# A change to a kernel

A Trainium2 kernel in raw Bass. Each change is traced through the code before it is run; then its result is given, and at the end why.

## The inputs

From the reference program:

~~~python
kernel_name = 'mk_adaln_attn_ffn_d1_seqx_r4_ac83b5'
~~~

The reference program's inputs, by name, type and shape:

~~~text
x: float32 [2, 1024, 256]
cond_8: float32 [2, 8]
L0_cond_W_base: float32 [256, 256]
L0_cond_b_base: float32 [256]
L0_cond_As: float32 [8, 16, 256]
L0_cond_Bs: float32 [8, 256, 16]
L0_attn_in_proj_w: float32 [1024, 256]
L0_attn_out_proj_w: float32 [256, 512]
L0_attn_conv_w_f: float32 [512, 4]
L0_attn_conv_b_f: float32 [512]
L0_attn_x_proj_w_f: float32 [48, 512]
L0_attn_dt_proj_w_f: float32 [512, 16]
L0_attn_dt_proj_b_f: float32 [512]
L0_attn_A_log_f: float32 [512, 16]
L0_attn_D_f: float32 [512]
L0_attn_conv_w_r: float32 [512, 4]
L0_attn_conv_b_r: float32 [512]
L0_attn_x_proj_w_r: float32 [48, 512]
L0_attn_dt_proj_w_r: float32 [512, 16]
L0_attn_dt_proj_b_r: float32 [512]
L0_attn_A_log_r: float32 [512, 16]
L0_attn_D_r: float32 [512]
L0_cond2_weight: float32 [8, 256, 256]
L0_cond2_mask: float32 [256, 256]
L0_cond2_bias: float32 [256]
L0_ffn_Wg: float32 [256, 8]
L0_ffn_bg: float32 [8]
L0_ffn_W1: float32 [8, 256, 1024]
L0_ffn_W2: float32 [8, 1024, 256]
L0_ffn_W3: float32 [8, 256, 1024]
~~~

## The kernel

This version passes the check below. Parts that the changes do not touch are left out, as marked.

~~~python
from contextlib import ExitStack
import numpy as np
import concourse.bass as bass
from concourse import mybir
F = mybir.dt.float32
I32 = mybir.dt.int32
U32 = mybir.dt.uint32
ALU = mybir.AluOpType
ACT = mybir.ActivationFunctionType
AX = mybir.AxisListType
NB, T, C = 2, 1024, 256
DI, NS, RK, KC = 512, 16, 16, 4
XD = RK + 2 * NS
E, H = 8, 1024
NTT = NB * T // 128
NT = (2 * NB * T + E * 127) // 128
PAD = KC - 1
NQ, NA = 2 * NB, 2 * NTT
TPB = T // 128
SL, TH = 64, T // 2
NU = NQ * SL
OWN_EVERY, OWN_AT = 6, 3
NR, ND, NH, NP, KD, LAG, NW = 3, 3, 3, 3, 6, 2, 3
def at(q, s):
    return q * SL + s
STEP_AT = {1: (0, 0, 1)}
CONV_AT, XD_AT = {}, {}
CONV_FROM, ROWS_FROM = [14, 2, 14], [38, 28, 38]
for q_ in range(NQ):
    STEP_AT |= {at(q_, 12 + 8 * w): (q_, 1, w) for w in range(2)}
    if q_ + 1 < NQ:
        STEP_AT |= {at(q_, 44 + 12 * w): (q_ + 1, 0, w) for w in range(2)}
        CONV_AT |= {at(q_, CONV_FROM[q_] + 3 * g): (q_ + 1, g // 2, g % 2) for g in range(8)}
        XD_AT |= {at(q_, ROWS_FROM[q_] + 2 * h): (q_ + 1, h) for h in range(2)}
WB_AT = {6 * b + g // 2: (b, g) for b in range(NB) for g in range(0, E, 2)}
X1_AT = {41: 0, 43: 1}
IN_AT = {45 + 2 * k: (k // 2, k % 2) for k in range(8)}
GATE_AT = {at(1, 34): (0, 1, 0), at(1, 36): (0, 1, 1), at(1, 38): (0, 1, 2), at(1, 40): (0, 1, 3),
           at(2, 1): (0, 0, 0), at(2, 4): (0, 0, 1), at(2, 6): (0, 0, 2), at(2, 8): (0, 0, 3),
           at(3, 18): (1, 1, 0), at(3, 22): (1, 1, 1), at(3, 33): (1, 1, 2), at(3, 35): (1, 1, 3),
           at(3, 57): (1, 0, 0), at(3, 59): (1, 0, 1), at(3, 61): (1, 0, 2), at(3, 63): (1, 0, 3)}
GATES = list(GATE_AT.values())
YG_AT = {g + 3: x for g, x in GATE_AT.items() if g + 3 < NU - 1}
XT_AT = {at(1, 47): (0, 1), at(2, 15): (0, 0), at(3, 42): (1, 1), at(3, 63): (1, 0)}
AHEAD = 8
XT_NO = {(0, 1): 2, (0, 0): 3, (1, 1): 4, (1, 0): 5}
OUT_AT = {at(1, 45): (0, 1, 0), at(1, 46): (0, 1, 1), at(2, 12): (0, 0, 0), at(2, 13): (0, 0, 1),
          at(3, 40): (1, 1, 0), at(3, 41): (1, 1, 1)}
TILE_AT = {at(1, 50): (0, 4), at(1, 54): (0, 5), at(1, 59): (0, 6), at(1, 63): (0, 7),
           at(2, 42): (0, 0), at(2, 46): (0, 1), at(2, 50): (0, 2), at(2, 54): (0, 3),
           at(3, 45): (1, 4), at(3, 48): (1, 5), at(3, 51): (1, 6), at(3, 54): (1, 7)}
TILES = list(TILE_AT.values()) + [(1, i) for i in range(4)]
TILE_NO = {x: k for k, x in enumerate(TILES)}
ROUTE = ["ed", "idx", "oh0", "oh1", "mm", "dn", "rc", "wt", "tot"] + [f"cs{e}" for e in range(E)] + [
    "cf", "tli", "sh", "tl", "tend", "tst", "cmp", "eif", "eid", "bse", "pa0", "pa1", "pa2",
    "pt0", "pos0", "pt1", "pos1", "posi", "lo", "hi", "lof", "hif", "hit", "rhs", "hot0", "hot1", "hot2", "hot3",
    "inv", "tokf", "des0", "des1", "tok", "des"]
RT = {name: k + 1 for k, name in enumerate(ROUTE)}
def build(nc, d, out):
    ctx = ExitStack()
    with ctx:
        def sb(name, shape, dt=F):
            return ctx.enter_context(nc.sbuf_tensor(name, shape, dt))
        def sem(name):
            return ctx.enter_context(nc.semaphore("s_" + name))
        class Arena:
            def __init__(self, tensor):
                self.tensor, self.at = tensor, 0
# ... lines 69 to 76 left out
        Y = [ctx.enter_context(nc.psum_tensor(f"ps_y{j}", [128, TH], F)) for j in range(2)]
        DU = ctx.enter_context(nc.psum_tensor("ps_du", [128, TH], F))
        U = ctx.enter_context(nc.psum_tensor("ps_u", [128, TH], F))
        DE = [ctx.enter_context(nc.psum_tensor(f"ps_de{k}", [128, TH], F)) for k in range(2)]
        P2 = [ctx.enter_context(nc.psum_tensor(f"ps{i}", [128, 512], F)) for i in range(2)]
        PS = Y + [DU, U] + DE + P2
        X_dram = nc.dram_tensor("X_scratch", (NB * T, C), F, kind="Internal").ap()
        bc_dram = nc.dram_tensor("bc_scratch", (NB * 2, 2 * NS, T), F, kind="Internal").ap()
        arena = sb("arena", [128, 42 * T + 8 * PAD])
        am = Arena(arena)
        X = [am.view(2, T) for _ in range(NB)]
        xp = am.view(4, T + 2 * PAD)
        xc = [am.view(4, T) for _ in range(2)]
        dt, ya = am.view(KD, TH), am.view(4, T)
        sc1, cdiag = am.view(2, TH), am.view(2, 4, 128)
# ... lines 92 to 100 left out
        wmT = sb("wmT", [128, NB, 2, C])
# ... lines 102 to 108 left out
        dtb = sb("dtb", [128, 2, 4])
# ... lines 110 to 124 left out
        HB = [slice(0, 512), slice(512, 1024)]
# ... lines 126 to 151 left out
        l_xi = [sem(f"l_xi{k}") for k in range(3)]
        l_add = sem("l_add")
        W0, W1, WX = 4 * 16, 12 * 16, 2 * 16
        full = [sem(f"full{p}") for p in range(8)]
        freed = [sem(f"freed{p}") for p in range(8)]
        dv_bss, pe_wm, dv_wm, dv_An, ac_A, gp_dz, gp_pad = (sem(n) for n in ("bss", "pwm", "wm", "An", "A", "dz", "pad"))
        ac_cv0, dv_cv, ac_xc, ac_cd, ac_sp, dv_dt = (sem(n) for n in ("cv0", "cv", "xc", "cd", "sp", "dt"))
        ac_dA, dv_du, gp_du, dv_u, gp_u, dv_sA, dv_sB, ac_hl, gp_hc, pe_y = (
            sem(n) for n in ("dA", "du", "gdu", "u", "gu_", "sA", "sB", "hl", "hc", "y"))
        dv_hc, dv_hl = sem("dhc"), sem("dhl")
        ac_dgD, pe_D, ac_ev, dv_fl = (sem(n) for n in ("dgD", "D", "ev", "fl"))
        ac_dgw, pe_wb, ac_z = (sem(n) for n in ("dgw", "pwb", "z"))
        ac_X, ac_XT, pe_lg, dv_mx = (sem(n) for n in ("X", "XT", "lg", "mx"))
# ... lines 165 to 167 left out
        def whole(t):
            return t[tuple(slice(None) for _ in t.shape)]
        def unit(i):
            q, s = divmod(i, SL)
            return q, s // 32, s // 16 % 2, s % 16
        def width_at(q, th, m):
            return (8 * q + 4 * th + m) % KD
        def own(i):
            return i % OWN_EVERY == OWN_AT
        def owned(i):
            return (i - OWN_AT) // OWN_EVERY + 1
        def cols_of(q, th):
            return slice(th * TH, th * TH + TH) if q % 2 == 0 else slice(T - th * TH - TH, T - th * TH)
        def nth_sum(q, th, m):
            return 8 * (q // 2) + 4 * th + m + 1
        def has_x(e, q, m, h):
            if q == 0:
                e.wait_ge(ac_xc, m + 1)
            else:
                is_read(e, ("cv", q, m, 1 - h if q % 2 else h))
        def tile_buffers(b, i):
            if (b, i // 4) != (1, 0):
                return i % 2, stg[:, i % 2, 0, :], stg[:, i % 2, 1, :], stg[:, i % 2, 2, :]
            sX, sB, sT = (xc[0][:, i, w * C:w * C + C] for w in range(3))
            return 2 + i, sX, sB, sT
        place, turns, taken, early_turns = {}, [0] * 8, [0] * 8, []
        def is_full(e, name):
            p, k = place[name]
            e.wait_ge(full[p], k)
            return p
        def is_read(e, name):
            p, k = place[name]
            e.wait_ge(freed[p], k)
        blk = ctx.enter_context(nc.Block())
        @blk.tensor
        def _(e):
            def take(name, banks):
                p = min(banks, key=lambda c: taken[c])
                taken[p] = len(place) + 1
                if turns[p]:
                    e.wait_ge(freed[p], turns[p])
                turns[p] += 1
                place[name] = (p, turns[p])
                return p
            def is_free(name):
                p, k = place[name]
                e.wait_ge(freed[p], k)
            early, both_side = [0, 1, 2, 3, 6, 7], [6, 7]
            def x1(b, h, banks):
                if b:
                    e.wait_ge(l_x, 16)
                got = [take(("x1", b, m, h), banks) for m in range(2)]
                for m, p in enumerate(got):
                    for k in range(2):
                        t = e.matmul(PS[p][:, :], wmT[:, b, k, m * 128:m * 128 + 128], X[b][:, k, HB[h]],
                                     start=(k == 0), stop=(k == 1))
                    t.then_inc(full[p], 1)
            def in_proj(b, m, h, banks):
                for hh_ in range(2):
                    for mm_ in range(2):
                        is_free(("x1", b, mm_, hh_))
                p = take(("in", b, m, h), banks)
                for k in range(2):
                    t = e.matmul(PS[p][:, :], ipT[:, k, m * 128:m * 128 + 128], X[b][:, k, HB[h]],
                                 start=(k == 0), stop=(k == 1))
                t.then_inc(full[p], 1)
            def x_rows(q, h, banks, ks=(0, 1, 2, 3)):
                if ks[0] == 0:
                    take(("xd", q, h), banks)
                p = place["xd", q, h][0]
                for k in ks:
                    has_x(e, q, k, h)
                    t = e.matmul(PS[p][0:XD, :], xpT[:, q % 2, k, :], xc[q % 2][:, k, HB[h]], start=(k == 0),
                                 stop=(k == 3))
                if ks[-1] == 3:
                    t.then_inc(full[p], 1)
            def conv(q, m, h, ks, banks):
                if ks[0] == 0:
                    for half in range(2):
                        is_free(("in", q // 2, m, half))
                    e.wait_ge(ac_cd, 4 * (q - 1) + m + 1)
                    take(("cv", q, m, h), banks)
                p = place["cv", q, m, h][0]
                for k in ks:
                    f = (2 * PAD - k if q % 2 else k) + h * 512
                    t = e.matmul(PS[p][:, :], cdiag[:, m % 2, k, :], xp[:, m, f:f + 512], start=(k == 0),
                                 stop=(k == KC - 1))
                if ks[-1] == KC - 1:
                    t.then_inc(full[p], 1)
            def step_width(q, th, m, banks):
                is_free(("xd", q, th))
                p = take(("dt", q, th, m), banks)
                e.matmul(PS[p][:, :], dtT[:, q % 2, m * 128:m * 128 + 128], xd[0:RK, HB[th]], start=True,
                         stop=True).then_inc(full[p], 1)
            def second_weight(b, g):
                if (b, g) == (0, 0):
                    e.wait_ge(l_w2c, 32)
                if g == 0:
                    take(("wb", b), [7])
                p = place["wb", b][0]
                e.wait_ge(ac_dgw, b * E + g + 1)
                t = e.matmul(PS[p][:, :], diag[:, g % 2, :], ya[:, g // 2, (g % 2) * 512:(g % 2) * 512 + 512],
                             start=(g == 0), stop=(g == E - 1))
                t.then_inc(full[p] if g == E - 1 else pe_wb, 1)
# ... lines 272 to 277 left out
            def out_block(b, h, mo, banks):
                p = take(("o", b, h, mo), banks)
                for k in range(4):
                    is_free(("z", b, h, k))
                    t = e.matmul(PS[p][:, :], opT[:, k, mo * 128:mo * 128 + 128], ya[:, k, HB[h]],
                                 start=(k == 0), stop=(k == 3))
                t.then_inc(full[p], 1)
            def tile(b, i, banks):
                cols = slice(i * 128, i * 128 + 128)
                for m in range(2):
                    is_free(("o", b, i // 4, m))
                if (b, i) == (0, 4):
                    is_free(("wb", NB - 1))
                p = take(("x2", b, i), banks)
                for k in range(2):
                    e.matmul(PS[p][:, 0:C], X[b][:, k, cols], wbot[:, b, k, :], start=(k == 0), stop=False)
                e.matmul(PS[p][:, 0:C], ones_r, bias2, start=False, stop=True)
                for k in range(2):
                    t = e.transpose(PS[p][:, C + k * 128:C + k * 128 + 128], X[b][:, k, cols], ident[:, :])
                t.then_inc(full[p], 1)
            def tile_T(b, i, banks):
                sX = tile_buffers(b, i)[1]
                e.wait_ge(ac_X, TILE_NO[b, i] + 1)
                p = take(("XT", b, i), banks)
                for k in range(2):
                    t = e.transpose(PS[p][:, k * 128:k * 128 + 128], sX[:, k * 128:k * 128 + 128], ident[:, :])
                t.then_inc(full[p], 1)
            def tile_lg(b, i):
                sT, p = tile_buffers(b, i)[3], place["XT", b, i][0]
                e.wait_ge(ac_XT, TILE_NO[b, i] + 1)
                for k in range(2):
                    e.matmul(PS[p][:, 0:E], sT[:, k * 128:k * 128 + 128], wg[:, k, :], start=(k == 0), stop=False)
                e.matmul(PS[p][:, 0:E], ones_r, bgr, start=False, stop=True).then_inc(pe_lg, 1)
            def add(i):
                q, th, pr, n = unit(i)
                for j in range(2):
                    m = 2 * pr + j
                    if n == 0:
                        if i >= 16:
                            qe, the, pre, _ = unit(i - 16)
                            e.wait_ge(dv_fl if qe % 2 else ac_ev, nth_sum(qe, the, 2 * pre + j))
                        e.wait_ge(ac_dgD, i // 16 * 2 + j + 1)
                        has_x(e, q, m, th)
                        e.matmul(Y[j][:, :], diag[:, 2 + j, :], xc[q % 2][:, m, HB[th]], start=True,
                                 stop=False).then_inc(pe_D, 1)
                e.wait_ge(gp_hc, i + 1)
                if own(i):
                    e.wait_ge(dv_hc, owned(i))
                for j in range(2):
                    t = e.matmul(Y[j][:, :], ident[:, :], hc[:, i % NP, j, :], start=False, stop=(n == 15))
                t.then_inc(pe_y, 1)
# ... lines 329 to 332 left out
                    t = e.matmul(PS[b][:, k * C:(k + 1) * C], asm[:, k * 128:k * 128 + 128], bss[:, b, :],
                                 start=True, stop=True)
                t.then_inc(pe_wm, 1)
            e.wait_ge(dv_wm, NB)
            e.wait_ge(l_x0, WX)
            for h in range(2):
                x1(0, h, early)
            e.wait_ge(l_ip, 16)
            for m in range(4):
                for h in range(2):
                    in_proj(0, m, h, early)
            e.wait_ge(l_w, W1)
            for h in range(2):
# ... lines 346 to 349 left out
            for m in range(2):
                step_width(0, 0, m, early)
            early_turns.extend(turns)
            taken[:] = [0] * 8
            for p in range(2):
                e.wait_ge(freed[p], turns[p])
            for i in range(NU + LAG):
                if i >= LAG:
                    add(i - LAG)
                if i >= NU:
                    continue
                tiles_on = any(g - 4 <= i <= g + 4 for g in TILE_AT)
                side = [6] if i < 14 or tiles_on else both_side
                for w in range(2):
                    if i - w in STEP_AT:
                        q, th, pr = STEP_AT[i - w]
                        step_width(q, th, 2 * pr + w, side)
                if i in CONV_AT:
                    conv(*CONV_AT[i], (0, 1), side)
                if i - 1 in CONV_AT:
                    conv(*CONV_AT[i - 1], (2, 3), side)
                if i in XD_AT:
                    x_rows(*XD_AT[i], side)
                if i - 1 in WB_AT:
                    b, g = WB_AT[i - 1]
                    second_weight(b, g)
                    second_weight(b, g + 1)
                if i in X1_AT:
                    x1(1, X1_AT[i], side)
                if i in IN_AT:
                    in_proj(1, *IN_AT[i], side)
                if i in GATE_AT:
                    gate(*GATE_AT[i], side)
                if i in OUT_AT:
                    out_block(*OUT_AT[i], side)
                if i in TILE_AT:
                    tile(*TILE_AT[i], side)
                if i - 2 in TILE_AT:
                    tile_T(*TILE_AT[i - 2], [7])
                if i - 4 in TILE_AT:
                    tile_lg(*TILE_AT[i - 4])
            e.wait_ge(dv_fl, 8 * NB - 2)
            e.wait_ge(dv_sB, NU)
            every = [2, 3, 4, 5, 6, 7, 0, 1]
            for mo in range(2):
                out_block(1, 0, mo, every)
            e.wait_ge(dv_fl, 8 * NB)
            for i in range(4):
# ... lines 398 to 402 left out
            for p in range(8):
                e.wait_ge(freed[p], turns[p])
            def warm(n):
                for _ in range(n):
                    e.matmul(PS[5][:, :], ident[:, :], opT[:, 0:2, :].rearrange("p k o -> p (k o)"), start=True,
                             stop=True)
# ... lines 409 to 465 left out
        def _(e):
            def x1(b, h):
                for m in range(2):
                    p = is_full(e, ("x1", b, m, h))
                    if m == 0:
                        is_full(e, ("x1", b, 1, h))
                    e.activation(X[b][:, m, HB[h]], PS[p][:, :], ACT.Identity, bias=bb[:, m:m + 1]).then_inc(freed[p], 1)
            def in_proj(b, m, h):
                p = is_full(e, ("in", b, m, h))
                if b:
                    for half in range(2):
                        is_full(e, ("cv", 1, m, half))
                e.activation(xp[:, m, PAD + h * 512:PAD + h * 512 + 512], PS[p][:, :], ACT.Copy).then_inc(freed[p], 1)
            def first_conv(m):
                for h in range(2):
                    is_read(e, ("in", 0, m, h))
                e.activation(xc[0][:, m, :], xp[:, m, 0:T], ACT.Identity, bias=cb[:, 0, m:m + 1],
                             scale=cw[:, 0, m, 0:1]).then_inc(ac_cv0, 1)
            def first_silu(m):
                e.wait_ge(dv_cv, 3 * (m + 1))
                e.activation(xc[0][:, m, :], xc[0][:, m, :], ACT.Silu).then_inc(ac_xc, 1)
            def conv_diag(q, m):
                if m >= 2 or q >= 2:
                    is_full(e, ("cv", q, m - 2, 1) if m >= 2 else ("cv", q - 1, m + 2, 1))
                for k in range(KC):
                    t = e.activation(cdiag[:, m % 2, k, :], ident[:, :], ACT.Copy, scale=cw[:, q % 2, m, k:k + 1])
                t.then_inc(ac_cd, 1)
            def silu(q, m, h):
                p = is_full(e, ("cv", q, m, h))
                if q >= 2:
                    e.wait_ge(pe_D, 8 * (q - 1))
                    e.wait_ge(dv_du, 4 * (q - 1))
                    e.wait_ge(gp_du, 4 * (q - 1))
                x = PS[p][:, ::-1] if q % 2 else PS[p][:, :]
                e.activation(xc[q % 2][:, m, HB[1 - h if q % 2 else h]], x, ACT.Silu,
                             bias=cb[:, q % 2, m:m + 1]).then_inc(freed[p], 1)
            def x_rows(q, h):
                p = is_full(e, ("xd", q, h))
                if q:
                    e.wait_ge(l_bc, 16 * q)
                    for m in range(4):
                        is_full(e, ("dt", q - 1, 1, m))
                e.activation(xd[:, HB[h]], PS[p][0:XD, :], ACT.Copy).then_inc(freed[p], 1)
            def step_width(q, th, m):
                k = 8 * q + 4 * th + m
                if k >= KD:
                    e.wait_ge(ac_dA, 16 * ((k - KD) // 2) + 16)
                    e.wait_ge(gp_du if m % 2 else dv_du, (k - KD) // 2 + 1)
                p = is_full(e, ("dt", q, th, m))
                w = dt[:, width_at(q, th, m), :]
                e.activation(w, PS[p][:, :], ACT.Identity, bias=dtb[:, q % 2, m:m + 1]).then_inc(freed[p], 1)
                is_read(e, ("dt", q, th, m))
                if k >= 2:
                    e.wait_ge(dv_dt, k - 1)
                e.activation(sc1[:, m % 2, :], w, ACT.Abs).then_inc(ac_sp, 1)
            def step_exp(q, th, pr):
                for j in range(2):
                    e.wait_ge(ac_sp, 6 * (4 * q + 2 * th + pr) + 1 + j)
                    e.activation(sc1[:, j, :], sc1[:, j, :], ACT.Exp, scale=-1.0).then_inc(ac_sp, 1)
            def step_ln(q, th, pr):
                for j in range(2):
                    e.wait_ge(ac_sp, 6 * (4 * q + 2 * th + pr) + 3 + j)
                    e.activation(sc1[:, j, :], sc1[:, j, :], ACT.Ln, bias=1.0).then_inc(ac_sp, 1)
            def second_weight(b, g):
                k = b * E + g
                if g >= 2:
                    e.wait_ge(pe_wb, b * (E - 1) + g - 1)
                elif b:
                    is_full(e, ("wb", 0))
                e.activation(diag[:, g % 2, :], ident[:, :], ACT.Copy, scale=condb[:, b, g:g + 1]).then_inc(ac_dgw, 1)
            def gate(b, h, m):
                p = is_full(e, ("z", b, h, m))
                e.activation(PS[p][:, :], PS[p][:, :], ACT.Silu).then_inc(ac_z, 1)
            def decay(i):
                q, th, pr, n = unit(i)
                if n == 0:
                    e.wait_ge(dv_dt, 8 * q + 4 * th + 2 * pr + 2)
                for j in (1, 0):
                    m = 2 * pr + j
                    if j and i >= 2:
                        e.wait_ge(dv_sA, i - 1)
                    if not j and i >= ND:
                        e.wait_ge(dv_sB, i - ND + 1)
                    t = e.activation(DE[i % 2][:, :] if j else dA[:, i % ND, :], dt[:, width_at(q, th, m), :], ACT.Exp,
                                     scale=An[:, q % 2, m, n:n + 1])
                t.then_inc(ac_dA, 1)
                if n == 0:
                    for j in range(2):
                        if i >= 16:
                            e.wait_ge(pe_D, i // 16 * 2 + j - 1)
                        e.activation(diag[:, 2 + j, :], ident[:, :], ACT.Copy,
                                     scale=Dd[:, q % 2, 2 * pr + j:2 * pr + j + 1]).then_inc(ac_dgD, 1)
            def keep_last(i):
                q, th, pr, n = unit(i)
                e.wait_ge(dv_sB, i + 1)
                j = 1 if own(i) else 0
                e.activation(hlast[:, 2 * pr + j:2 * pr + 2, n], hh[:, i % NH, j:2, TH - 1], ACT.Copy).then_inc(ac_hl, 1)
            def evac(i):
                q, th, pr, n = unit(i)
                e.wait_ge(pe_y, i + 1)
                if q == 0 and th == 0:
                    is_full(e, ("wb", NB - 1))
                elif q:
                    for mo in range(2):
                        is_full(e, ("o", q // 2 - 1, 0, mo))
                for j in range(2):
                    e.activation(ya[:, 2 * pr + j, HB[th]], Y[j][:, :], ACT.Copy).then_inc(ac_ev, 1)
            def tile(b, i):
                st, sX, sB, sT = tile_buffers(b, i)
                p = is_full(e, ("x2", b, i))
                if st < 2 and TILE_NO[b, i] >= 2:
                    e.wait_ge(l_st[st], 32 * (TILE_NO[b, i] // 2))
                e.activation(sX, PS[p][:, 0:C], ACT.Copy).then_inc(ac_X, 1)
            def tile_T(b, i):
                st, sX, sB, sT = tile_buffers(b, i)
                p = is_full(e, ("XT", b, i))
                if st < 2 and TILE_NO[b, i] >= 2:
                    e.wait_ge(pe_lg, TILE_NO[b, i] - 1)
                e.activation(sT, PS[p][:, 0:C], ACT.Copy).then_inc(ac_XT, 1)
            e.wait_ge(l_w, W1)
            e.activation(An[:, :, :, :], Al[:, :, :, :], ACT.Exp).then_inc(ac_A, 1)
            e.wait_ge(l_x0, WX)
            for h in range(2):
# ... lines 589 to 603 left out
            e.wait_ge(dv_An, 1)
            for i in range(NU + LAG):
                if i < NU:
                    decay(i)
                if i >= 2 and unit(i - 2)[1] == 0:
                    keep_last(i - 2)
                if i >= LAG and (i - LAG) % 16 == 15 and unit(i - LAG)[0] % 2 == 0:
                    evac(i - LAG)
                if i >= NU:
                    continue
                for w in range(2):
                    if i - 1 - w in STEP_AT:
                        q, th, pr = STEP_AT[i - 1 - w]
                        step_width(q, th, 2 * pr + w)
                if i - 3 in STEP_AT:
                    step_exp(*STEP_AT[i - 3])
                if i - 4 in STEP_AT:
                    step_ln(*STEP_AT[i - 4])
                if i + 2 in CONV_AT and CONV_AT[i + 2][2] == 0:
                    conv_diag(*CONV_AT[i + 2][:2])
                if i - 2 in CONV_AT:
                    silu(*CONV_AT[i - 2])
                if i - 1 in XD_AT:
                    x_rows(*XD_AT[i - 1])
                if i in WB_AT:
                    b, g = WB_AT[i]
                    second_weight(b, g)
                    second_weight(b, g + 1)
                if i - 1 in X1_AT:
                    x1(1, X1_AT[i - 1])
                if i - 1 in IN_AT:
                    in_proj(1, *IN_AT[i - 1])
                if i - 1 in GATE_AT:
                    gate(*GATE_AT[i - 1])
                if i - 1 in TILE_AT:
                    tile(*TILE_AT[i - 1])
# ... lines 640 to 646 left out
            e.wait_ge(dv_rt, RT["ed"])
            e.activation(ed, ed, ACT.Exp).then_inc(ac_ex, 1)
            def xT(i):
                e.wait_ge(pe_tx, i + 1)
# ... lines 651 to 673 left out
        def _(e):
            def first_conv(m, k):
                if k == 1:
                    e.wait_ge(ac_cv0, m + 1)
                else:
                    e.wait_ge(dv_cv, 3 * m + k - 1)
                acc = xc[0][:, m, :]
                e.scalar_tensor_tensor(acc, xp[:, m, k:k + T], cw[:, 0, m, k:k + 1], acc, ALU.mult,
                                       ALU.add).then_inc(dv_cv, 1)
            def step_width(q, th, m):
                k = 8 * q + 4 * th + m
                e.wait_ge(ac_sp, 6 * (k // 2) + 5 + k % 2)
                w = dt[:, width_at(q, th, m), :]
                e.scalar_tensor_tensor(w, w, 0.0, sc1[:, m % 2, :], ALU.max, ALU.add).then_inc(dv_dt, 1)
            def second_weights(b):
                p = is_full(e, ("wb", b))
                e.tensor_tensor(wbot[:, b, :, :].rearrange("p k o -> p (k o)"), X[1][:, 0, 0:512], PS[p][:, :],
                                ALU.mult).then_inc(freed[p], 1)
            def du(i):
                q, th, pr, n = unit(i)
                e.wait_ge(dv_dt, 8 * q + 4 * th + 2 * pr + 1)
                has_x(e, q, 2 * pr, th)
                if i:
                    e.wait_ge(dv_u, i)
                e.tensor_tensor(DU[:, :], dt[:, width_at(q, th, 2 * pr), :], xc[q % 2][:, 2 * pr, HB[th]],
                                ALU.mult).then_inc(dv_du, 1)
            def u(i):
                turn = i // 2
                e.wait_ge(dv_du, i // 16 + 1)
                if i:
                    e.wait_ge(dv_sB, i)
                if i and own(i - 1):
                    e.wait_ge(dv_hc, owned(i - 1))
                e.wait_ge(l_ring[turn % NR], 32 * (turn // NR + 1))
                e.tensor_tensor(U[:, :], DU[:, :], ring[:, turn % NR, 0, i % 2, :], ALU.mult).then_inc(dv_u, 1)
            def scans(i):
                q, th, pr, n = unit(i)
                e.wait_ge(ac_dA, i + 1)
                e.wait_ge(gp_u, i // 2 + 1)
                if i >= NH:
                    e.wait_ge(gp_hc, i - NH + 1)
                x = i % 32
                if th:
                    e.wait_ge(ac_hl, 32 * q + (x + 1 if x >= NH else 32 + x - NH + 1))
                elif x >= NH:
                    e.wait_ge(ac_hl, 32 * q + x - NH + 1)
                e.tensor_tensor_scan(hh[:, i % NH, 1, :], DE[i % 2][:, :], uA[:, i // 2 % 2, i % 2, :],
                                     hlast[:, 2 * pr + 1, n:n + 1] if th else 0.0, ALU.mult, ALU.add).then_inc(dv_sA, 1)
                e.wait_ge(dv_u, i + 1)
                e.tensor_tensor_scan(U[:, :] if own(i) else hh[:, i % NH, 0, :], dA[:, i % ND, :], U[:, :],
                                     hlast[:, 2 * pr, n:n + 1] if th else 0.0, ALU.mult, ALU.add).then_inc(dv_sB, 1)
            def own_product(i):
                q, th, pr, n = unit(i)
                turn = i // 2
                e.wait_ge(dv_sB, i + 1)
                if th == 0:
                    e.tensor_copy(hlast[:, 2 * pr, n:n + 1], U[:, TH - 1:TH]).then_inc(dv_hl, 1)
                if i >= NP:
                    e.wait_ge(pe_y, i - NP + 1)
                e.tensor_tensor(hc[:, i % NP, 0, :], U[:, :], ring[:, turn % NR, 1, i % 2, :], ALU.mult).then_inc(dv_hc, 1)
            def flip(i):
                q, th, pr, n = unit(i)
                e.wait_ge(pe_y, i + 1)
                for m in (2 * pr, 2 * pr + 1):
                    e.wait_ge(ac_ev, nth_sum(q, 1, m))
                    half = ya[:, m, cols_of(q, th)]
                    e.tensor_tensor(half, half, Y[m % 2][:, ::-1], ALU.add).then_inc(dv_fl, 1)
            def gated(b, h, m):
                p = place["z", b, h, m][0]
                e.wait_ge(ac_z, GATES.index((b, h, m)) + 1)
                e.wait_ge(dv_fl, nth_sum(2 * b + 1, 1 - h, m))
                e.tensor_tensor(ya[:, m, HB[h]], ya[:, m, HB[h]], PS[p][:, :], ALU.mult).then_inc(freed[p], 1)
            def out_block(b, h, mo):
                p = is_full(e, ("o", b, h, mo))
                e.wait_ge(l_x, 16 * XT_NO[b, h])
                e.tensor_tensor(X[b][:, mo, HB[h]], PS[p][:, :], X[b][:, mo, HB[h]], ALU.add).then_inc(freed[p], 1)
            def tile(b, i):
                st, sX, sB, sT = tile_buffers(b, i)
                p = place["x2", b, i][0]
                e.wait_ge(ac_X, TILE_NO[b, i] + 1)
                if st < 2 and TILE_NO[b, i] >= 2:
                    e.wait_ge(l_st[st], 32 * (TILE_NO[b, i] // 2))
                e.tensor_tensor(sB, PS[p][:, C:2 * C], sX, ALU.add).then_inc(freed[p], 1)
            def tile_top(b, i):
                tt = b * TPB + i
                p = place["XT", b, i][0]
                e.wait_ge(pe_lg, TILE_NO[b, i] + 1)
                e.max(mx[:, tt, :], PS[p][:, 0:E]).then_inc(dv_mx, 1)
                e.wait_ge(dv_mx, TILE_NO[b, i] + 1)
                e.max_index(mi[:, tt, :], mx[:, tt, :], PS[p][:, 0:E]).then_inc(freed[p], 1)
            e.wait_ge(l_w0, W0)
            for b in range(NB):
                e.tensor_scalar(bss[:, b, :], bst[:, :], wrep[:, b:b + 1], 2.0, ALU.mult, ALU.mult).then_inc(dv_bss, 1)
            for b in range(NB):
                e.wait_ge(pe_wm, b + 1)
                e.tensor_tensor(wmT[:, b, :, :], PS[b][:, :].rearrange("p (k o) -> p k o", k=2), wbT[:, :, :],
                                ALU.add).then_inc(dv_wm, 1)
            e.wait_ge(ac_A, 1)
            e.tensor_scalar(An[:, :, :, :], An[:, :, :, :], -1.0, None, ALU.mult).then_inc(dv_An, 1)
            for m in range(4):
                for k in range(1, KC):
                    first_conv(m, k)
            for m in range(2):
                step_width(0, 0, m)
            for p in range(2, 6):
                if early_turns[p]:
                    e.wait_ge(freed[p], early_turns[p])
            for i in range(NU + LAG):
                if i < NU and i % 16 == 0:
                    du(i)
                if i < NU:
                    u(i)
                    scans(i)
                    if own(i):
                        own_product(i)
                if i >= LAG and (i - LAG) % 16 == 15 and unit(i - LAG)[0] % 2:
                    flip(i - LAG)
                if i >= NU:
                    continue
                if i - 5 in STEP_AT:
                    q, th, pr = STEP_AT[i - 5]
                    for j in range(2):
                        step_width(q, th, 2 * pr + j)
                if i in (5, 11):
                    second_weights(i // 11)
                if i in YG_AT:
                    gated(*YG_AT[i])
                if i - 2 in OUT_AT:
                    out_block(*OUT_AT[i - 2])
                if i - 2 in TILE_AT:
                    tile(*TILE_AT[i - 2])
                if i - 5 in TILE_AT:
                    tile_top(*TILE_AT[i - 5])
            for m in (2, 3):
                gated(1, 0, m)
            for mo in range(2):
                out_block(1, 0, mo)
            for i in range(4):
                tile(1, i)
            for i in range(4):
                tile_top(1, i)
            def after(name):
                e.wait_ge(dv_rt, RT[name])
            def column(v, n):
                return v.rearrange("p (a o) -> p a o", o=1).to_broadcast([128, NA, n])
            for i in range(TPB):
                is_read(e, ("XT", 1, i))
            for k in range(2 + 4):
                e.wait_ge(l_st[k], 32 * (6 if k < 2 else 1))
            e.tensor_tensor(ed, mx[:, :, 1], mx[:, :, 0], ALU.subtract).then_inc(dv_rt, 1)
            e.tensor_copy(idxf, mi[:, :, 0:2]).then_inc(dv_rt, 1)
# ... lines 825 to 828 left out
            after("oh1")
            e.tensor_tensor(mm, oh0, oh1, ALU.add).then_inc(dv_rt, 1)
            e.wait_ge(ac_ex, 1)
            e.tensor_scalar(dn, ed, 1.0, None, ALU.add).then_inc(dv_rt, 1)
            after("dn")
            e.reciprocal(wt[:, 0, :], dn).then_inc(dv_rt, 1)
# ... lines 835 to 839 left out
            for k in range(E):
                e.tensor_tensor_scan(cs[:, :, k], ones[:, 0:NTT], tot[:, :, k], 0.0, ALU.mult, ALU.add).then_inc(dv_rt, 1)
            after(f"cs{E - 1}")
            e.tensor_scalar(cf, cs[:, NTT - 1, :], 127.0, None, ALU.add).then_inc(dv_rt, 1)
# ... lines 844 to 894 left out
            after("inv")
            e.tensor_scalar(tokf, inv[:, 0, :], -1.0, None, ALU.add).then_inc(dv_rt, 1)
            e.scalar_tensor_tensor(desf, inv[:, 0, :], 0.0, dump[:, 0:1].to_broadcast([128, NT]), ALU.is_equal,
                                   ALU.mult).then_inc(dv_rt, 1)
            after("des0")
            e.tensor_tensor(desf, tokf, desf, ALU.add).then_inc(dv_rt, 1)
            e.tensor_scalar(tok[:, :], tokf, 0.0, None, ALU.max).then_inc(dv_rt, 1)
            after("des1")
            e.tensor_copy(dest[:, :], desf).then_inc(dv_rt, 1)
            def scale(i):
                e.wait_ge(l_xi[i % 3], 16 * (i // 3 + 1))
                if i >= 2:
                    e.wait_ge(pe_tx, i - 1)
                e.tensor_scalar(xw[:, i % 2, :], xi[:, i % 3, :], inv[:, 1, i:i + 1], None, ALU.mult).then_inc(dv_xw, 1)
            def hidden(i, c):
                e.wait_ge(pe_gu, 4 * i + 2 * c + 2)
                e.wait_ge(ac_sg, 2 * i + c + 1)
                if i >= 2:
                    e.wait_ge(pe_yy, i - 1)
                e.tensor_tensor(hT[:, i % 2, 4 * c:4 * c + 4, :].rearrange("p k t -> p (k t)"), PS[2 + c][:, :],
                                sg[:, c, :], ALU.mult).then_inc(dv_hm, 1)
            scale(0)
            for i in range(NT):
                if i + 1 < NT:
                    scale(i + 1)
                hidden(i, 0)
                hidden(i, 1)
        @blk.gpsimd
        def _(e):
            def du(turn):
                q, th, pr, n = unit(2 * turn)
                m = 2 * pr + 1
                e.wait_ge(dv_dt, 8 * q + 4 * th + m + 1)
                has_x(e, q, m, th)
                if turn:
                    e.wait_ge(gp_u, turn)
                e.tensor_tensor(duA, dt[:, width_at(q, th, m), :], xc[q % 2][:, m, HB[th]], ALU.mult).then_inc(gp_du, 1)
            def u(turn):
                if turn % 8 == 0:
                    du(turn)
                e.wait_ge(gp_du, turn // 8 + 1)
                e.wait_ge(l_ring[turn % NR], 32 * (turn // NR + 1))
                if turn >= 2:
                    e.wait_ge(dv_sA, 2 * turn - 2)
                e.tensor_tensor(uA[:, turn % 2, :, :], duA.rearrange("p (o t) -> p o t", o=1).to_broadcast([128, 2, TH]),
                                ring[:, turn % NR, 0, :, :], ALU.mult).then_inc(gp_u, 1)
            def product(i):
                turn = i // 2
                e.wait_ge(dv_sA if own(i) else dv_sB, i + 1)
                e.wait_ge(l_ring[turn % NR], 32 * (turn // NR + 1))
                if i >= NP:
                    e.wait_ge(pe_y, i - NP + 1)
                if own(i):
                    e.tensor_tensor(hc[:, i % NP, 1, :], hh[:, i % NH, 1, :], ring[:, turn % NR, 1, i % 2, :],
                                    ALU.mult).then_inc(gp_hc, 1)
                    return
                c = ring[:, turn % NR, 1, i % 2, :].rearrange("p (o t) -> p o t", o=1).to_broadcast([128, 2, TH])
                e.tensor_tensor(hc[:, i % NP, :, :], hh[:, i % NH, :, :], c, ALU.mult).then_inc(gp_hc, 1)
            e.memset(xp[:, 0, PAD:PAD + C], 0.0).then_inc(gp_dz, 1)
            e.memset(xp[:, :, 0:PAD], 0.0)
            e.memset(xp[:, :, PAD + T:], 0.0).then_inc(gp_pad, 1)
            u(0)
            for i in range(NU):
                product(i)
                if i % 2 == 0 and i + 2 < NU:
                    u(i // 2 + 1)
            def column(v, n):
                return v.rearrange("p (a o) -> p a o", o=1).to_broadcast([128, NA, n])
            e.wait_ge(dv_rt, RT["hit"])
            e.tensor_tensor(rhs[:, :, 1, :], hit, column(wt.rearrange("p s a -> p (s a)"), NT),
# ... lines 965 to 971 left out
            def add_out(i):
                e.wait_ge(ac_yo, i + 1)
                e.wait_ge(l_add, 16 * i) if i else e.wait_ge(l_dump, 16)
                e.indirect_dma_start(out, bass.IndirectOffsetOnAxis(dest[:, i:i + 1], 0), yo[:, i % 3, :], None,
                                     compute_op=ALU.add).then_inc(l_add, 16)
            for i in range(3):
                fetch(i)
# ... lines 979 to 998 left out
            def keep_rows(q):
                for h in range(2):
                    is_read(e, ("xd", q, h))
                e.dma_start(bc_dram[q], xd[RK:XD, :]).then_inc(l_bc, 16)
# ... lines 1003 to 1067 left out
def layout(i):
# ... lines 1069 to 1082 left out
    def both(k, fn):
        return ca(np.stack([fn(f[f"L0_attn_{k}_f"]), fn(f[f"L0_attn_{k}_r"])], axis=1))
# ... lines 1085 to 1100 left out
    ids = np.tile(np.arange(NB * T, dtype=np.float32).reshape(NTT, 128).T + 1, (1, 2))
# ... lines 1102 to 1108 left out
def kernel(**inputs):
# ... lines 1110 to 1114 left out
    d = {k: nc.dram_tensor("in_" + k, a.shape, mybir.dt.from_np(a.dtype), kind="ExternalInput").ap()
         for k, a in arrays.items()}
    out = nc.dram_tensor("out_x", (NB * T + 128, C), F, kind="ExternalOutput").ap()
# ... lines 1118 to 1122 left out
~~~

## The check

Each version is built for the chip and then run in the instruction-level simulator with its race detector on. The run must end, and the outputs must be finite and agree with the reference within bounds. A version can fail by a data race, a semaphore race, a deadlock, NaN or inf, wrong values, a read of memory that it has not written, or a refusal by the build. The simulator fills memory that was never written with NaN and refuses most reads of bytes that still belong to an earlier tile.

## Change 1, to the kernel above

~~~diff
--- before.py
+++ after.py
@@ -19,7 +19,7 @@
 TPB = T // 128
 SL, TH = 64, T // 2
 NU = NQ * SL
-OWN_EVERY, OWN_AT = 6, 3
+OWN_EVERY, OWN_AT = 4, 3
 NR, ND, NH, NP, KD, LAG, NW = 3, 3, 3, 3, 6, 2, 3
 def at(q, s):
     return q * SL + s
@@ -33,11 +33,11 @@
         CONV_AT |= {at(q_, CONV_FROM[q_] + 3 * g): (q_ + 1, g // 2, g % 2) for g in range(8)}
         XD_AT |= {at(q_, ROWS_FROM[q_] + 2 * h): (q_ + 1, h) for h in range(2)}
 WB_AT = {6 * b + g // 2: (b, g) for b in range(NB) for g in range(0, E, 2)}
-X1_AT = {41: 0, 43: 1}
-IN_AT = {45 + 2 * k: (k // 2, k % 2) for k in range(8)}
+X1_AT = {41: (0, 0), 42: (0, 1), 44: (1, 0), 45: (1, 1)}
+IN_AT = {47 + 2 * k: (k // 2, k % 2) for k in range(8)}
 GATE_AT = {at(1, 34): (0, 1, 0), at(1, 36): (0, 1, 1), at(1, 38): (0, 1, 2), at(1, 40): (0, 1, 3),
            at(2, 1): (0, 0, 0), at(2, 4): (0, 0, 1), at(2, 6): (0, 0, 2), at(2, 8): (0, 0, 3),
-           at(3, 18): (1, 1, 0), at(3, 22): (1, 1, 1), at(3, 33): (1, 1, 2), at(3, 35): (1, 1, 3),
+           at(3, 24): (1, 1, 0), at(3, 27): (1, 1, 1), at(3, 33): (1, 1, 2), at(3, 35): (1, 1, 3),
            at(3, 57): (1, 0, 0), at(3, 59): (1, 0, 1), at(3, 61): (1, 0, 2), at(3, 63): (1, 0, 3)}
 GATES = list(GATE_AT.values())
 YG_AT = {g + 3: x for g, x in GATE_AT.items() if g + 3 < NU - 1}
@@ -46,9 +46,9 @@
 XT_NO = {(0, 1): 2, (0, 0): 3, (1, 1): 4, (1, 0): 5}
 OUT_AT = {at(1, 45): (0, 1, 0), at(1, 46): (0, 1, 1), at(2, 12): (0, 0, 0), at(2, 13): (0, 0, 1),
           at(3, 40): (1, 1, 0), at(3, 41): (1, 1, 1)}
-TILE_AT = {at(1, 50): (0, 4), at(1, 54): (0, 5), at(1, 59): (0, 6), at(1, 63): (0, 7),
-           at(2, 42): (0, 0), at(2, 46): (0, 1), at(2, 50): (0, 2), at(2, 54): (0, 3),
-           at(3, 45): (1, 4), at(3, 48): (1, 5), at(3, 51): (1, 6), at(3, 54): (1, 7)}
+TILE_AT = {at(1, 48): (0, 4), at(1, 52): (0, 5), at(1, 57): (0, 6), at(1, 62): (0, 7),
+           at(2, 43): (0, 0), at(2, 47): (0, 1), at(2, 52): (0, 2), at(2, 58): (0, 3),
+           at(3, 44): (1, 4), at(3, 47): (1, 5), at(3, 50): (1, 6), at(3, 53): (1, 7)}
 TILES = list(TILE_AT.values()) + [(1, i) for i in range(4)]
 TILE_NO = {x: k for k, x in enumerate(TILES)}
 ROUTE = ["ed", "idx", "oh0", "oh1", "mm", "dn", "rc", "wt", "tot"] + [f"cs{e}" for e in range(E)] + [
@@ -155,7 +155,8 @@
         full = [sem(f"full{p}") for p in range(8)]
         freed = [sem(f"freed{p}") for p in range(8)]
         dv_bss, pe_wm, dv_wm, dv_An, ac_A, gp_dz, gp_pad = (sem(n) for n in ("bss", "pwm", "wm", "An", "A", "dz", "pad"))
-        ac_cv0, dv_cv, ac_xc, ac_cd, ac_sp, dv_dt = (sem(n) for n in ("cv0", "cv", "xc", "cd", "sp", "dt"))
+        ac_cv0, dv_cv, ac_xc, ac_cd, ac_sp, ac_se, ac_ln, gp_dt = (
+            sem(n) for n in ("cv0", "cv", "xc", "cd", "sp", "se", "ln", "dt"))
         ac_dA, dv_du, gp_du, dv_u, gp_u, dv_sA, dv_sB, ac_hl, gp_hc, pe_y = (
             sem(n) for n in ("dA", "du", "gdu", "u", "gu_", "sA", "sB", "hl", "hc", "y"))
         dv_hc, dv_hl = sem("dhc"), sem("dhl")
@@ -213,15 +214,14 @@
                 p, k = place[name]
                 e.wait_ge(freed[p], k)
             early, both_side = [0, 1, 2, 3, 6, 7], [6, 7]
-            def x1(b, h, banks):
+            def x1(b, h, m, banks):
                 if b:
                     e.wait_ge(l_x, 16)
-                got = [take(("x1", b, m, h), banks) for m in range(2)]
-                for m, p in enumerate(got):
-                    for k in range(2):
-                        t = e.matmul(PS[p][:, :], wmT[:, b, k, m * 128:m * 128 + 128], X[b][:, k, HB[h]],
-                                     start=(k == 0), stop=(k == 1))
-                    t.then_inc(full[p], 1)
+                p = take(("x1", b, m, h), banks)
+                for k in range(2):
+                    t = e.matmul(PS[p][:, :], wmT[:, b, k, m * 128:m * 128 + 128], X[b][:, k, HB[h]],
+                                 start=(k == 0), stop=(k == 1))
+                t.then_inc(full[p], 1)
             def in_proj(b, m, h, banks):
                 for hh_ in range(2):
                     for mm_ in range(2):
@@ -336,7 +336,8 @@
             e.wait_ge(dv_wm, NB)
             e.wait_ge(l_x0, WX)
             for h in range(2):
-                x1(0, h, early)
+                for m in range(2):
+                    x1(0, h, m, early)
             e.wait_ge(l_ip, 16)
             for m in range(4):
                 for h in range(2):
@@ -353,13 +354,8 @@
             taken[:] = [0] * 8
             for p in range(2):
                 e.wait_ge(freed[p], turns[p])
-            for i in range(NU + LAG):
-                if i >= LAG:
-                    add(i - LAG)
-                if i >= NU:
-                    continue
-                tiles_on = any(g - 4 <= i <= g + 4 for g in TILE_AT)
-                side = [6] if i < 14 or tiles_on else both_side
+            def side_work(i):
+                side = [6] if i < 14 else both_side
                 for w in range(2):
                     if i - w in STEP_AT:
                         q, th, pr = STEP_AT[i - w]
@@ -369,13 +365,15 @@
                 if i - 1 in CONV_AT:
                     conv(*CONV_AT[i - 1], (2, 3), side)
                 if i in XD_AT:
-                    x_rows(*XD_AT[i], side)
+                    x_rows(*XD_AT[i], side, (0, 1))
+                if i - 1 in XD_AT:
+                    x_rows(*XD_AT[i - 1], side, (2, 3))
                 if i - 1 in WB_AT:
                     b, g = WB_AT[i - 1]
                     second_weight(b, g)
                     second_weight(b, g + 1)
                 if i in X1_AT:
-                    x1(1, X1_AT[i], side)
+                    x1(1, *X1_AT[i], side)
                 if i in IN_AT:
                     in_proj(1, *IN_AT[i], side)
                 if i in GATE_AT:
@@ -385,9 +383,14 @@
                 if i in TILE_AT:
                     tile(*TILE_AT[i], side)
                 if i - 2 in TILE_AT:
-                    tile_T(*TILE_AT[i - 2], [7])
+                    tile_T(*TILE_AT[i - 2], side)
                 if i - 4 in TILE_AT:
                     tile_lg(*TILE_AT[i - 4])
+            for i in range(NU + LAG):
+                if i < NU:
+                    side_work(i)
+                if i >= LAG:
+                    add(i - LAG)
             e.wait_ge(dv_fl, 8 * NB - 2)
             e.wait_ge(dv_sB, NU)
             every = [2, 3, 4, 5, 6, 7, 0, 1]
@@ -512,20 +515,20 @@
                     e.wait_ge(ac_dA, 16 * ((k - KD) // 2) + 16)
                     e.wait_ge(gp_du if m % 2 else dv_du, (k - KD) // 2 + 1)
                 p = is_full(e, ("dt", q, th, m))
-                w = dt[:, width_at(q, th, m), :]
-                e.activation(w, PS[p][:, :], ACT.Identity, bias=dtb[:, q % 2, m:m + 1]).then_inc(freed[p], 1)
-                is_read(e, ("dt", q, th, m))
+                bias = dtb[:, q % 2, m:m + 1]
+                e.activation(dt[:, width_at(q, th, m), :], PS[p][:, :], ACT.Relu, bias=bias).then_inc(ac_sp, 1)
                 if k >= 2:
-                    e.wait_ge(dv_dt, k - 1)
-                e.activation(sc1[:, m % 2, :], w, ACT.Abs).then_inc(ac_sp, 1)
+                    e.wait_ge(gp_dt, k - 1)
+                e.activation(sc1[:, m % 2, :], PS[p][:, :], ACT.Abs, bias=bias).then_inc(freed[p], 1)
             def step_exp(q, th, pr):
                 for j in range(2):
-                    e.wait_ge(ac_sp, 6 * (4 * q + 2 * th + pr) + 1 + j)
-                    e.activation(sc1[:, j, :], sc1[:, j, :], ACT.Exp, scale=-1.0).then_inc(ac_sp, 1)
+                    is_read(e, ("dt", q, th, 2 * pr + j))
+                    e.activation(sc1[:, j, :], sc1[:, j, :], ACT.Exp, scale=-1.0).then_inc(ac_se, 1)
             def step_ln(q, th, pr):
                 for j in range(2):
-                    e.wait_ge(ac_sp, 6 * (4 * q + 2 * th + pr) + 3 + j)
-                    e.activation(sc1[:, j, :], sc1[:, j, :], ACT.Ln, bias=1.0).then_inc(ac_sp, 1)
+                    k = 8 * q + 4 * th + 2 * pr + j
+                    e.wait_ge(ac_se, k + 1)
+                    e.activation(sc1[:, j, :], sc1[:, j, :], ACT.Ln, bias=1.0).then_inc(ac_ln, 1)
             def second_weight(b, g):
                 k = b * E + g
                 if g >= 2:
@@ -539,7 +542,7 @@
             def decay(i):
                 q, th, pr, n = unit(i)
                 if n == 0:
-                    e.wait_ge(dv_dt, 8 * q + 4 * th + 2 * pr + 2)
+                    e.wait_ge(gp_dt, 8 * q + 4 * th + 2 * pr + 2)
                 for j in (1, 0):
                     m = 2 * pr + j
                     if j and i >= 2:
@@ -607,8 +610,8 @@
                     decay(i)
                 if i >= 2 and unit(i - 2)[1] == 0:
                     keep_last(i - 2)
-                if i >= LAG and (i - LAG) % 16 == 15 and unit(i - LAG)[0] % 2 == 0:
-                    evac(i - LAG)
+                if i > LAG and (i - LAG - 1) % 16 == 15 and unit(i - LAG - 1)[0] % 2 == 0:
+                    evac(i - LAG - 1)
                 if i >= NU:
                     continue
                 for w in range(2):
@@ -623,14 +626,14 @@
                     conv_diag(*CONV_AT[i + 2][:2])
                 if i - 2 in CONV_AT:
                     silu(*CONV_AT[i - 2])
-                if i - 1 in XD_AT:
-                    x_rows(*XD_AT[i - 1])
+                if i - 2 in XD_AT:
+                    x_rows(*XD_AT[i - 2])
                 if i in WB_AT:
                     b, g = WB_AT[i]
                     second_weight(b, g)
                     second_weight(b, g + 1)
-                if i - 1 in X1_AT:
-                    x1(1, X1_AT[i - 1])
+                if i - 1 in X1_AT and X1_AT[i - 1][1]:
+                    x1(1, X1_AT[i - 1][0])
                 if i - 1 in IN_AT:
                     in_proj(1, *IN_AT[i - 1])
                 if i - 1 in GATE_AT:
@@ -680,18 +683,13 @@
                 acc = xc[0][:, m, :]
                 e.scalar_tensor_tensor(acc, xp[:, m, k:k + T], cw[:, 0, m, k:k + 1], acc, ALU.mult,
                                        ALU.add).then_inc(dv_cv, 1)
-            def step_width(q, th, m):
-                k = 8 * q + 4 * th + m
-                e.wait_ge(ac_sp, 6 * (k // 2) + 5 + k % 2)
-                w = dt[:, width_at(q, th, m), :]
-                e.scalar_tensor_tensor(w, w, 0.0, sc1[:, m % 2, :], ALU.max, ALU.add).then_inc(dv_dt, 1)
             def second_weights(b):
                 p = is_full(e, ("wb", b))
                 e.tensor_tensor(wbot[:, b, :, :].rearrange("p k o -> p (k o)"), X[1][:, 0, 0:512], PS[p][:, :],
                                 ALU.mult).then_inc(freed[p], 1)
             def du(i):
                 q, th, pr, n = unit(i)
-                e.wait_ge(dv_dt, 8 * q + 4 * th + 2 * pr + 1)
+                e.wait_ge(gp_dt, 8 * q + 4 * th + 2 * pr + 1)
                 has_x(e, q, 2 * pr, th)
                 if i:
                     e.wait_ge(dv_u, i)
@@ -773,8 +771,6 @@
             for m in range(4):
                 for k in range(1, KC):
                     first_conv(m, k)
-            for m in range(2):
-                step_width(0, 0, m)
             for p in range(2, 6):
                 if early_turns[p]:
                     e.wait_ge(freed[p], early_turns[p])
@@ -790,10 +786,6 @@
                     flip(i - LAG)
                 if i >= NU:
                     continue
-                if i - 5 in STEP_AT:
-                    q, th, pr = STEP_AT[i - 5]
-                    for j in range(2):
-                        step_width(q, th, 2 * pr + j)
                 if i in (5, 11):
                     second_weights(i // 11)
                 if i in YG_AT:
@@ -921,10 +913,16 @@
                 hidden(i, 1)
         @blk.gpsimd
         def _(e):
+            def step_width(q, th, m):
+                k = 8 * q + 4 * th + m
+                e.wait_ge(ac_sp, k + 1)
+                e.wait_ge(ac_ln, k + 1)
+                w = dt[:, width_at(q, th, m), :]
+                e.tensor_tensor(w, w, sc1[:, m % 2, :], ALU.add).then_inc(gp_dt, 1)
             def du(turn):
                 q, th, pr, n = unit(2 * turn)
                 m = 2 * pr + 1
-                e.wait_ge(dv_dt, 8 * q + 4 * th + m + 1)
+                e.wait_ge(gp_dt, 8 * q + 4 * th + m + 1)
                 has_x(e, q, m, th)
                 if turn:
                     e.wait_ge(gp_u, turn)
@@ -953,8 +951,14 @@
             e.memset(xp[:, 0, PAD:PAD + C], 0.0).then_inc(gp_dz, 1)
             e.memset(xp[:, :, 0:PAD], 0.0)
             e.memset(xp[:, :, PAD + T:], 0.0).then_inc(gp_pad, 1)
+            for m in range(2):
+                step_width(0, 0, m)
             u(0)
             for i in range(NU):
+                if i - 5 in STEP_AT:
+                    q, th, pr = STEP_AT[i - 5]
+                    for j in range(2):
+                        step_width(q, th, 2 * pr + j)
                 product(i)
                 if i % 2 == 0 and i + 2 < NU:
                     u(i // 2 + 1)
~~~

### Trace

1. The diff, in order.
- `OWN_EVERY` 6→4: which units use `U`, `dv_hc`, `owned`.
- `X1_AT` becomes four `(h, m)` entries, at 41, 42, 44, 45; `IN_AT` starts at 47; two gates of q=3 move to 216 and 219; `TILE_AT` moves.
- `dv_dt` goes; `ac_se`, `ac_ln`, `gp_dt` come (eight names, eight strings).
- PE `x1` takes one bank per call instead of two together; the early calls loop over m.
- PE loop: `side_work(i)` now precedes `add(i - LAG)`; side banks are [6, 7] whenever i >= 14; `x_rows` is split over two trips; `tile_T` uses `side`.
- ScalarE: Relu into `dt`, Abs straight from PSUM, then Exp, Ln; evac one trip later; `x_rows` at i-2; `x1` only after the m=1 entry.
- VectorE loses `step_width`; GpSimd gains it on `dt` and `sc1`.

2. Ownership. Own units are now 3, 7, 11; `owned(7)` = (7-3)//4+1 = 2, the second `dv_hc`. PE add(7) waits `dv_hc` 2, and `u(8)` waits the same 2 before overwriting U. hc slot 7%3=1 is rewritten after `pe_y` >= 5, so add(4) is complete. 32 is a multiple of 4, so a unit and its th=1 partner are owned alike. Closed by `e.wait_ge(dv_hc, owned(i - 1))`.

3. Softplus chain. For k=0: Relu gives `ac_sp`=1, Abs gives freed, Exp waits `is_read(("dt",0,0,0))`, Ln waits `ac_se` 1, GpSimd waits `ac_sp` 1 and `ac_ln` 1. max(x,0)+ln(1+exp(-|x|)) is right, with the bias in both PSUM reads. Does one freed cover both reads? ScalarE is strict FIFO by the Trainium skill's PSUM page, and the increment is on the later of the two. `sc1` reuse at k=2 waits `gp_dt` 1, which is its reader k=0. GpSimd's operands `dt` and `sc1` lie in SBUF, which is legal; only the ScalarE touches the PSUM part.

4. Slot reuse of `dt`. k=6 lands in slot 0 and waits `ac_dA` 16 and `dv_du` 1, so decays 0..15 and the product are done. Its readers wait `gp_dt`: unit 48 needs 8, made on GpSimd trip 25. Unit 16 needs 4, made on trip 6, and GpSimd `u(8)` is issued on trip 14. Trip 6 needs the Ln of scalar trip 5, whose decay(5) needs scans(4) and so product(1). No cycle here.

5. PE order. Before side_work(i), adds up to i-3 are issued. VectorE `own_product(i)` needs `pe_y` i-2, which is add(i-3). ScalarE evac on trip i also needs add(i-3). So side work that needs consumer trip i stands, unless a flip lies in that trip. For i < 60 flip never runs, since q is 0. Closed for the first trips.

6. How `take` picks. `min(banks, key=lambda c: taken[c])` takes the least recently taken; with two banks from i=14 this is strict alternation, and each take waits until its bank's previous turn is freed. At trip 14 bank 6 was last taken at 13 and bank 7 at 7 (the second "wb"), so conv 14 → 7 and conv 17 → 6. Trip 20: step → 7, conv → 6. Trip 21: step → 7, which needs the scalar's release on its trip 21; fine. Convs 23..35 → 6,7,6,7,6.

7. Split x_rows. Taken at 38 → 7, finished at 39, freed on scalar trip 40. Taken at 40 → 6, finished at 41. Does a second take fall between 40 and its finish? On trip 41 the `i - 1 in XD_AT` line comes before X1, and there is no step or conv, so it closes. The pairs 92/94 and 166/168 have no other take within a trip either.

8. X1, h=0. Trip 41: (0,0) → 7, after xd 38 is freed. Trip 42: (0,1) → 6, after xd 40 is freed on scalar trip 42. Scalar trip 43 runs `x1(1, 0)` with both full, and frees both. Good.

9. X1, h=1. STEP_AT has at(0, 44) = 44, and `if i - w in STEP_AT` puts its two takes on trips 44 (w=0) and 45 (w=1), each ahead of x1 inside `side_work`. So:
- trip 44: step k=8 → 7; x1 (h=1, m=0) → 6;
- trip 45: step k=9 → 7, waiting for k=8's release on scalar trip 45 (`gp_dt` 7 is long met); then x1 (h=1, m=1) → the least recently taken, 6.
That last take issues `e.wait_ge(freed[p], turns[p])` on bank 6, whose previous turn is x1 (1, m=0, h=1).

10. Who frees that turn? Only ScalarE's `x1(1, 1)`, on trip 46 (`X1_AT[45][1]` is 1; the m=0 entry at 44 is skipped). Its m=0 pass does `is_full(e, ("x1", b, m, h))`, then `if m == 0: is_full(e, ("x1", b, 1, h))` before the activation that increments freed[6]. The second full is incremented by the matmul that PE would issue after the wait of step 9. It is also full[6] at the very next turn, so no other increment can meet it. PE waits for ScalarE and ScalarE waits for PE: a cycle on every schedule. The old code took both banks together at 43, clear of any step take.

11. Is the alternation certain? `place` and `turns` are filled in PE build order and `taken` gets `len(place) + 1`, always growing. Should the parity at 41 be swapped, the two takes on either side of step 45 would still share one bank. The left-out gate and ring_load code takes no side bank near trip 44: the first gate entry is at 98.

12. Later places. After tile_T at g+2, a second take before tile_lg at g+4 would stall too. For g=112 only the x2 take at 116 falls between; for g=171, T is at 173 and lg at 175, with one x2 take at 175. Neither matters once trip 45 stops.

13. Weighing. The softplus move and the new ownership order their accesses. The x1 pair split around the step take at 45 is certain and is met in the first quarter: PE stops in side_work(45), ScalarE on trip 46, then the others starve. Forecast: a deadlock.

Verdict before the run: it deadlocks (chance of passing: 2 in 100).

### Result

The version deadlocked.

~~~text
DeadlockException: Deadlock detected!
simulate(): machine quiescent with 20 timeline(s) still parked — deadlock:
  Core 0: PE waits for ACT, ACT waits for PE.
  Core 0: PE is stuck at I-467 (Matmult, kernel.py:222): s_freed6 (Sem142) is 13 and must be >= 14. ACT I-4658 (Activation, kernel.py:475) would add 1, but ACT is stuck at it; 50 more instructions would add to it.
  Core 0: ACT is stuck a
~~~

## Trying a fix

Step 10 found it: PE waits for s_freed6 at 14 and ACT, stuck at I-4658, would add it; the message is cut there. The x1 pair needs adjacent takes, clear of step 45. Likewise, T at 241 needs tile_top(241), behind flip(239), which needs add(239); mend both.

~~~diff
--- before.py
+++ after.py
@@ -34,5 +34,5 @@
         XD_AT |= {at(q_, ROWS_FROM[q_] + 2 * h): (q_ + 1, h) for h in range(2)}
 WB_AT = {6 * b + g // 2: (b, g) for b in range(NB) for g in range(0, E, 2)}
-X1_AT = {41: (0, 0), 42: (0, 1), 44: (1, 0), 45: (1, 1)}
+X1_AT = {41: (0, 0), 42: (0, 1), 45: (1, 0), 46: (1, 1)}
 IN_AT = {47 + 2 * k: (k // 2, k % 2) for k in range(8)}
 GATE_AT = {at(1, 34): (0, 1, 0), at(1, 36): (0, 1, 1), at(1, 38): (0, 1, 2), at(1, 40): (0, 1, 3),
@@ -49,5 +49,5 @@
 TILE_AT = {at(1, 48): (0, 4), at(1, 52): (0, 5), at(1, 57): (0, 6), at(1, 62): (0, 7),
            at(2, 43): (0, 0), at(2, 47): (0, 1), at(2, 52): (0, 2), at(2, 58): (0, 3),
-           at(3, 44): (1, 4), at(3, 47): (1, 5), at(3, 50): (1, 6), at(3, 53): (1, 7)}
+           at(3, 45): (1, 4), at(3, 48): (1, 5), at(3, 51): (1, 6), at(3, 54): (1, 7)}
 TILES = list(TILE_AT.values()) + [(1, i) for i in range(4)]
 TILE_NO = {x: k for k, x in enumerate(TILES)}
~~~

The step take at 45 now precedes both x1 takes, so they get different banks; ACT frees both on trip 47 for in_proj. Tiles at 237 to 246 put the second transpose at 242, when add(239) is already issued, so flip(239) can finish. No tile bank is retaken before its logits. The remaining risk is a wait in left-out gate, ring or store code, or a race that the first deadlock hid. Chance of passing: 83 in 100.

The patched version passed the check.

The run confirms that the two patched lines together clear the deadlock and pass the check; the patched version was not run on a chip. It does not prove the `TILE_AT` hunk alone, since no run met the stop at 241. This is a cure. Given up are the earlier second x1 pair and the new q=3 tile places. Taking both x1 banks in one PE call would be another mend for the x1 pair, but it would leave the cycle at trip 241.

## Why change 1 failed

A bank taken for one half must not be wanted again before the other half has its own, since the consumer frees neither until both are full. The rule comes from the code. The old `x1` took both banks in one call at 43, with no step take between. In the patched version the step take at 45 and the pair fall on 6, 7, 6. The waits are real semaphore waits, so a chip would hang too.

The trace in hindsight. The trace found the reported cycle. Steps 9 and 10 decided it.

Step 4 is false at "decay(5) needs scans(4) and so product(1)": `e.wait_ge(dv_sA, i - 1)` is 4, met by scans(3), which needs `gp_hc` 1, product(0).

Step 12 is right about the two places that it names, but it is incomplete: it missed the second cycle, at the transpose take on trip 241. Step 5 left flip trips open. The patched version lacks this cycle; in the failing one it was never reached, so the code alone shows it. Before the change, `add(239)` was issued ahead of the side work of trip 241.

Step 11 reasoned about left-out gate and ring_load lines, which are not printed.

To carry over. When a paired bank take is split over trips while its consumer waits for both halves before freeing either, list every other take between the halves and check that the halves get different banks. When PE side work moves ahead of `add`, also check each consumer that waits on `pe_y` before it frees a bank.
